# A change to a kernel

A Trainium2 kernel in raw Bass. Each change is traced through the code before it is run; then its result is given, and at the end why.

## The inputs

The reference program's inputs, by name, type and shape:

~~~text
x: float32 [16, 128, 256]
cond_2048: float32 [16, 256]
L0_cond_coupling: float32 [256, 256]
L0_cond_bias: float32 [256]
L0_ffn_W_router: float32 [8, 256]
L0_ffn_W_sgate: float32 [1, 256]
L0_ffn_Ws_gate_up: float32 [256, 1408]
L0_ffn_Ws_down: float32 [704, 256]
L0_ffn_We_gate_up: float32 [8, 256, 352]
L0_ffn_We_down: float32 [8, 176, 256]
~~~

## The kernel

This version passes the check below.

~~~python
import math
import numpy as np
from contextlib import ExitStack
import concourse.bass as bass
from concourse import mybir
F32 = mybir.dt.float32
F16 = mybir.dt.float16
BF16 = mybir.dt.bfloat16
U32 = mybir.dt.uint32
ALU = mybir.AluOpType
ACT = mybir.ActivationFunctionType
AX = mybir.AxisListType
P = 128
B, T, N = 16, 128, 256
KC = N // P
CB = KC * B
STEPS = 8
BLOCKS = T // STEPS
TOK = STEPS * B
STAGES = 4 * STEPS
E, I_MOE, I_SH = 8, 176, 704
F = E * I_MOE + I_SH
TILES = -(-F // P)
FP = TILES * P
GROUP = 4
GROUPS = -(-TILES // GROUP)
DT, EPSILON, ALPHA, BETA, CLAMP = 0.01, 0.08, 0.7, 0.8, 20.0
C = [0.5 * DT, 0.5 * DT, DT, DT / 6.0]
SHIFT = ALPHA / BETA
A1 = C[0] * EPSILON
PB = A1 * BETA
PG = A1 * C[0]
W3 = 11184811 / 2.0 ** 25
W1 = 1.0 - 2.0 * W3
P_IN_Q = [1.0 - PB, 2.0 * (1.0 - PB + PB ** 2), (1.0 - 2.0 * PB + 2.0 * PB ** 2 - 2.0 * PB ** 3) / 3.0]
P_NEXT = 1.0 - PB / 3.0 * (6.0 - 6.0 * PB + 4.0 * PB ** 2 - 2.0 * PB ** 3)
Q_NEXT = [PG / 3.0 * x for x in (1.0 - 2.0 * PB + 2.0 * PB ** 2 - 2.0 * PB ** 3, 2.0 - 2.0 * PB + 2.0 * PB ** 2,
                                 2.0 - 2.0 * PB, 1.0)]
R2_Q1 = 1.0 - PG
R3_Q1 = 1.0 + 2.0 * PB * PG
R3_Q2 = -2.0 * PG
R4_Q1 = -W3 - 2.0 * PB ** 2 * PG / 3.0
R4_Q2 = W3 + 2.0 * PB * PG / 3.0
R4_Q3 = 2.0 * W3 - 2.0 * PG / 3.0
assert np.float32(R3_Q1) == 1.0
SQUARE = [math.sqrt(c / 3.0) for c in C]
LINEAR = [C[0] + 1.0, C[1], C[2], C[3] + W1]
P_LOW, P_HIGH = C[0] * (-CLAMP - SHIFT), C[0] * (CLAMP - SHIFT)
UP_AT = list(range(2, 19))
SILU_AT = [s + 1 for s in UP_AT]
HIDE_AT = [s + 2 for s in UP_AT]
SPREAD_AT = [12, 15, 19, 23, 27]
COPY_AT = [SPREAD_AT[j // GROUP] + 1 + (j % GROUP) // 2 for j in range(TILES)]
WEIGH_AT = list(range(13, 30))
DOWN_AT = [19, 19, 20, 20, 21, 21, 22, 22, 23, 24, 25, 26, 27, 28, 29, 30, 31]
assert len(UP_AT) == len(DOWN_AT) == len(WEIGH_AT) == TILES and len(SPREAD_AT) == GROUPS
assert all(w >= max(s, c) and d > w for w, s, c, d in zip(WEIGH_AT, HIDE_AT, COPY_AT, DOWN_AT))
WARM = [6, 10, 1, 1, 1, 1, 1, 1, 1, 1, 1, 1, 0, 1, 1, 0, 1, 1, 1, 0, 0, 0, 0, 2, 5, 5, 5, 2, 5, 5, 5, 5]
DRIVES = (C[0], C[2], C[3])
ROUTE_OPS = 7
ROUTE_AT = {1: (0, 1), 2: (2,), 4: (3,), 5: (4,), 6: (5,), 7: (6,)}
FINISH_AT = [2, 3]
def program(nc, x, cond, coupling, bias, w_up, w_down, w_route, identity, spread, iota, e_base, out):
    ctx = ExitStack()
    with ctx:
        def sb(name, shape, dt=F32):
            return ctx.enter_context(nc.sbuf_tensor(name, shape, dt))
        def pb(name):
            return ctx.enter_context(nc.psum_tensor(name, [P, 512], F32))
        def sem(name):
            return ctx.enter_context(nc.semaphore(name))
        xs = sb("xs", [P, T, KC, B])
        cf = sb("cf", [P, KC, N])
        bias_s = sb("bias_s", [P, KC])
        wf = sb("wf", [P, KC, 2, F])
        wd = sb("wd", [P, TILES, N])
        wr = sb("wr", [P, KC, E + 1])
        ident = sb("ident", [P, P])
        ident_b = sb("ident_b", [P, P], BF16)
        sel = sb("sel", [96, FP], BF16)
        iota_s = sb("iota_s", [P, E])
        e_s = sb("e_s", [P, E])
        ones = sb("ones", [P, P])
        c16 = sb("c16", [P, 2, KC, N], F16)
        w16 = sb("w16", [P, 2, KC, 2, FP], F16)
        drive = sb("drive", [P, T, 3, KC, B])
        bias_c = sb("bias_c", [P, 3, KC])
        most = sb("most", [P, 2])
        most1 = sb("most1", [1, 2])
        ebits = sb("ebits", [P, 2], U32)
        scale = sb("scale", [P, 2])
        unscale = sb("unscale", [P, 2])
        c_un = sb("c_un", [P, 4])
        q_trace = sb("q_trace", [P, KC, STEPS, B])
        q_raw = sb("q_raw", [P, KC, B])
        q_in = [None] + [sb(f"q{k}", [P, KC, B]) for k in (2, 3, 4)]
        p_first = sb("p_first", [P, KC, B])
        p_now = sb("p_now", [P, KC, B])
        p_sum = sb("p_sum", [P, KC, B])
        th_hi = sb("th_hi", [P, KC, B], F16)
        th_lo = sb("th_lo", [P, KC, B], F16)
        th = sb("th", [P, KC, B])
        square = sb("square", [P, KC, B])
        cubic = sb("cubic", [P, KC, B])
        force = sb("force", [P, KC, B])
        p_factor = sb("p_factor", [P, 4, KC * B])
        p_part = sb("p_part", [P, 4, KC * B])
        rest = [sb(f"rest{k}", [P, KC, B]) for k in (1, 2, 3, 4)]
        base = sb("base", [P, 3, KC * B])
        base3 = sb("base3", [P, KC, B])
        q1_part = sb("q1_part", [P, KC, B])
        base4 = sb("base4", [P, KC, B])
        q2_part = sb("q2_part", [P, KC, B])
        base42 = sb("base42", [P, KC, B])
        q_hi = sb("q_hi", [P, KC, TOK], F16)
        q_lo = sb("q_lo", [P, KC, TOK], F16)
        logit = sb("logit", [P, E + 1])
        top = sb("top", [P, 1])
        shifted = sb("shifted", [P, E])
        expo = sb("expo", [P, E])
        best = sb("best", [P, 8])
        which = sb("which", [P, 8], U32)
        which_f = sb("which_f", [P, 2])
        total = sb("total", [P, 1])
        share = sb("share", [P, 1])
        prob = sb("prob", [P, 2])
        first = sb("first", [P, E])
        second = sb("second", [P, E])
        gate_t = sb("gate_t", [P, 1])
        comb = sb("comb", [P, E + 1])
        comb_r = sb("comb_r", [P, E + 1])
        comb3 = sb("comb3", [P, 3, 32], BF16)
        comb_t = sb("comb_t", [96, TOK], BF16)
        comb_s = sb("comb_s", [P, TILES, TOK])
        act_s = sb("act_s", [P, 4, TOK])
        hidden = sb("hidden", [P, TILES, TOK])
        out_s = sb("out_s", [P, KC, TOK])
        coup_ps = pb("coup_ps")
        route_ps = pb("route_ps")
        up_ps = [pb(f"up_ps{i}") for i in range(4)]
        down_ps = pb("down_ps")
        warm_ps = pb("warm_ps")
        comb_tp = route_ps[0:96, 64:128].bitcast(BF16)
        in_core = sem("in_core")
        in_const = sem("in_const")
        in_x = sem("in_x")
        in_w = sem("in_w")
        in_wd = sem("in_wd")
        setup_v = sem("setup_v")
        setup_t = sem("setup_t")
        setup_a = sem("setup_a")
        zeroed = sem("zeroed")
        q_ready = sem("q_ready")
        q_clipped = sem("q_clipped")
        hi_ready = sem("hi_ready")
        tanh_ready = sem("tanh_ready")
        squared = sem("squared")
        lo_ready = sem("lo_ready")
        coupled = sem("coupled")
        cubed = sem("cubed")
        forced = sem("forced")
        rested = sem("rested")
        p_summed = sem("p_summed")
        p_clipped = sem("p_clipped")
        rest1_ready = sem("rest1_ready")
        p_parted = sem("p_parted")
        based = sem("based")
        based_q = sem("based_q")
        parted = sem("parted")
        q_split = sem("q_split")
        logits_ready = sem("logits_ready")
        routed = sem("routed")
        exp_ready = sem("exp_ready")
        gate_ready = sem("gate_ready")
        prob_ready = sem("prob_ready")
        turned = sem("turned")
        turned_copied = sem("turned_copied")
        spread_ready = sem("spread_ready")
        comb_copied = sem("comb_copied")
        up_ready = sem("up_ready")
        silu_ready = sem("silu_ready")
        hidden_ready = sem("hidden_ready")
        weighed = sem("weighed")
        down_ready = sem("down_ready")
        out_ready = sem("out_ready")
        stored = sem("stored")
        SETUP_V = 21
        PARTS = 6
        BASE_Q = 5
        block = ctx.enter_context(nc.Block())
        def q0_of(i):
            return q_trace[:, :, (i - 1) % STEPS, :]
        def blocks(block_of):
            for b in range(BLOCKS):
                block_of(b, b - 1 if b else None)
        @block.sync
        def _(sync):
            sync.dma_start(cf[:], coupling).then_inc(in_core, 16)
            sync.dma_start(q_trace[:, :, STEPS - 1, :], cond).then_inc(in_core, 16)
            sync.dma_start(q_raw[:], cond).then_inc(in_core, 16)
            sync.dma_start(p_first[:], cond).then_inc(in_core, 16)
            sync.dma_start(bias_s[:], bias).then_inc(in_core, 16)
            sync.dma_start(ident[:], identity).then_inc(in_const, 16)
            sync.dma_start(xs[:], x).then_inc(in_x, 16)
            sync.dma_start(wf[:], w_up).then_inc(in_w, 16)
            sync.dma_start(wr[:], w_route).then_inc(in_const, 16)
            sync.dma_start(sel[:], spread).then_inc(in_const, 16)
            sync.dma_start(iota_s[:], iota).then_inc(in_const, 16)
            sync.dma_start(e_s[:], e_base).then_inc(in_const, 16)
            sync.dma_start(wd[:, 0:TILES - 1, :], w_down[0:(TILES - 1) * P, :].rearrange(
                "(j p) n -> p j n", p=P)).then_inc(in_wd, 16)
            sync.dma_start(wd[0:F % P, TILES - 1, :], w_down[(TILES - 1) * P:F, :]).then_inc(in_wd, 16)
            def store(f):
                sync.wait_ge(out_ready, KC * (f + 1))
                sync.dma_start(out[:, :, bass.ts(f, TOK)], out_s[:]).then_inc(stored, 16)
            for f in range(BLOCKS):
                store(f)
            sync.wait_ge(stored, 16 * BLOCKS)
        @block.scalar
        def _(act):
            act.wait_ge(zeroed, 1)
            nc.scalar.activation(gate_t[:], gate_t[:], ACT.Silu)
            act.wait_ge(in_core, 5 * 16)
            for d, c in enumerate(DRIVES):
                nc.scalar.activation(bias_c[:, d, :], bias_s[:], ACT.Copy, bias=-c * SHIFT, scale=c
                                     ).then_inc(setup_a, 1)
            act.wait_ge(setup_a, 3)
            act.wait_ge(in_x, 16)
            for m in range(KC):
                for d, c in enumerate(DRIVES):
                    nc.scalar.activation(drive[:, :, d, m, :], xs[:, :, m, :], ACT.Identity,
                                         bias=bias_c[:, d, m:m + 1], scale=c).then_inc(setup_a, 1)
            def tanh(b, st):
                if st % 4:
                    q = q_in[st % 4]
                else:
                    q = q_raw
                if isinstance(b, int) and b == 0 and st == 0:
                    act.wait_ge(in_core, 5 * 16)
                else:
                    act.wait_ge(q_ready, b * STAGES + st)
                nc.scalar.activation(th_hi[:], q[:], ACT.Tanh).then_inc(hi_ready, 1)
                nc.scalar.activation(th[:], q[:], ACT.Tanh).then_inc(tanh_ready, 1)
                if st % 4 == 0:
                    t = (b * STAGES + st) // 4
                    if t:
                        act.wait_ge(q_clipped, t)
                    q = q0_of(st // 4)
                else:
                    q = q[:]
                nc.scalar.activation(square[:], q, ACT.Square, scale=SQUARE[st % 4]).then_inc(squared, 1)
            def ffn(f, st):
                if st == 0:
                    act.wait_ge(q_clipped, (f + 1) * STEPS)
                    if not (isinstance(f, int) and f == 0):
                        act.wait_ge(up_ready, f * TILES)
                    nc.scalar.copy(q_hi[:], q_trace[:].rearrange("p m t b -> p m (t b)")).then_inc(q_split, 1)
                if st == 2:
                    act.wait_ge(routed, f * ROUTE_OPS + 1)
                    nc.scalar.activation(gate_t[:], logit[:, E:E + 1], ACT.Tanh, scale=0.5).then_inc(gate_ready, 1)
                if st == 5:
                    act.wait_ge(routed, f * ROUTE_OPS + 5)
                    nc.scalar.mul(prob[:], best[:, 0:2], share[:, 0:1]).then_inc(prob_ready, 1)
                if st in (8, 9):
                    act.wait_ge(parted, f * PARTS + (2, 4)[st - 8])
                    if st == 8:
                        nc.scalar.copy(comb3[:, 0, 0:E + 1], comb[:]).then_inc(parted, 1)
                    else:
                        nc.scalar.copy(comb3[:, 1, 0:E + 1], comb_r[:]).then_inc(parted, 1)
                if st == SPREAD_AT[0] - 1:
                    act.wait_ge(turned, f + 1)
                    nc.scalar.copy(comb_t[:], comb_tp).then_inc(turned_copied, 1)
                for j in range(TILES):
                    if SILU_AT[j] == st:
                        act.wait_ge(up_ready, f * TILES + j + 1)
                        if not (isinstance(f, int) and f * TILES + j < 4):
                            act.wait_ge(hidden_ready, f * TILES + j - 3)
                        nc.scalar.activation(act_s[:, j % 4, :], up_ps[j % 4][:, 0:TOK], ACT.Silu,
                                             scale=unscale[:, 1:2]).then_inc(silu_ready, 1)
                    if COPY_AT[j] == st:
                        act.wait_ge(spread_ready, f * GROUPS + j // GROUP + 1)
                        if not (isinstance(f, int) and f == 0):
                            act.wait_ge(weighed, f * TILES + j - TILES + 1)
                        nc.scalar.copy(comb_s[:, j, :], route_ps[:, (j % GROUP) * TOK:(j % GROUP + 1) * TOK]
                                       ).then_inc(comb_copied, 1)
            def one_block(b, f):
                for st in range(STAGES):
                    tanh(b, st)
                    if f is not None:
                        if isinstance(f, int) and st == 0:
                            act.wait_ge(setup_v, SETUP_V)
                        ffn(f, st)
            blocks(one_block)
            for st in range(STAGES):
                ffn(BLOCKS - 1, st)
        @block.tensor
        def _(pe):
            def largest(n, col):
                pe.wait_ge(setup_v, n)
                nc.tensor.matmul(route_ps[0:1, 0:P], most[:, col:col + 1], ident[:], start=True,
                                 stop=True).then_inc(setup_t, 1)
                pe.wait_ge(setup_v, n + 1)
                nc.tensor.matmul(route_ps[:, 0:1], ones[0:1, :], most1[0:1, col:col + 1], start=True,
                                 stop=True).then_inc(setup_t, 1)
            pe.wait_ge(in_const, 5 * 16)
            largest(1, 0)
            largest(10, 1)
            def couple(b, st):
                pe.wait_ge(hi_ready, b * STAGES + st + 1)
                if isinstance(b, int) and b == 0 and st == 0:
                    pe.wait_ge(setup_v, 9)
                for part in range(2):
                    for m in range(KC):
                        for k in range(KC):
                            nc.tensor.matmul(coup_ps[:, m * B:(m + 1) * B], c16[:, part, k, m * P:(m + 1) * P],
                                             th_hi[:, k, :], start=part == m == k == 0, stop=False,
                                             skip_group_check=True)
                pe.wait_ge(lo_ready, b * STAGES + st + 1)
                for m in range(KC):
                    for k in range(KC):
                        last = nc.tensor.matmul(coup_ps[:, m * B:(m + 1) * B], c16[:, 0, k, m * P:(m + 1) * P],
                                                th_lo[:, k, :], start=False, stop=True, skip_group_check=True)
                last.then_inc(coupled, 1)
            def ffn(f, st):
                first_block = isinstance(f, int) and f == 0
                if st == 0:
                    pe.wait_ge(q_clipped, (f + 1) * STEPS)
                    if not first_block:
                        pe.wait_ge(comb_copied, f * TILES)
                    for k in range(KC):
                        last = nc.tensor.matmul(route_ps[:, 0:E + 1], q_trace[:, k, :, :], wr[:, k, :],
                                                start=k == 0, stop=k == KC - 1)
                    last.then_inc(logits_ready, 1)
                if st == SPREAD_AT[0] - 2:
                    pe.wait_ge(parted, (f + 1) * PARTS)
                    nc.tensor.transpose(comb_tp, comb3[:].rearrange("p a b -> p (a b)"), ident_b[:]
                                        ).then_inc(turned, 1)
                for g in range(GROUPS):
                    if SPREAD_AT[g] == st:
                        if g == 0:
                            pe.wait_ge(turned_copied, f + 1)
                        else:
                            pe.wait_ge(comb_copied, f * TILES + g * GROUP)
                        tiles = range(g * GROUP, min(TILES, (g + 1) * GROUP))
                        for j in tiles:
                            last = nc.tensor.matmul(route_ps[:, (j % GROUP) * TOK:(j % GROUP + 1) * TOK],
                                                    sel[:, j * P:(j + 1) * P], comb_t[:], start=True, stop=True)
                        last.then_inc(spread_ready, 1)
                for j in range(TILES):
                    if UP_AT[j] == st:
                        if j == 0:
                            pe.wait_ge(q_split, 2 * (f + 1))
                        if not (isinstance(f, int) and f * TILES + j < 4):
                            pe.wait_ge(hidden_ready, f * TILES + j - 3)
                        for h in range(2):
                            n = 0
                            for k in range(KC):
                                for part, q in ((0, q_hi), (0, q_lo), (1, q_hi)):
                                    last = nc.tensor.matmul(
                                        up_ps[j % 4][:, h * TOK:(h + 1) * TOK],
                                        w16[:, part, k, h, j * P:(j + 1) * P], q[:, k, :],
                                        start=n == 0, stop=n == 3 * KC - 1)
                                    n += 1
                        last.then_inc(up_ready, 1)
                for j in range(TILES):
                    if DOWN_AT[j] == st:
                        pe.wait_ge(weighed, f * TILES + j + 1)
                        if j == 0 and not first_block:
                            pe.wait_ge(out_ready, KC * f)
                        for m in range(KC):
                            last = nc.tensor.matmul(down_ps[:, m * TOK:(m + 1) * TOK],
                                                    wd[:, j, m * P:(m + 1) * P], hidden[:, j, :],
                                                    start=j == m == 0, stop=j == TILES - 1,
                                                    skip_group_check=True)
                        last.then_inc(down_ready, 1)
            def one_block(b, f):
                for st in range(STAGES):
                    couple(b, st)
                    if f is not None:
                        if isinstance(f, int) and st == 0:
                            pe.wait_ge(in_wd, 2 * 16)
                            pe.wait_ge(setup_v, SETUP_V)
                        ffn(f, st)
                        for _ in range(WARM[st]):
                            nc.tensor.matmul(warm_ps[:, 0:P], c16[:, 0, 0, 0:P], c16[:, 0, 0, 0:P],
                                             start=True, stop=True)
            blocks(one_block)
            for st in range(STAGES):
                ffn(BLOCKS - 1, st)
        @block.vector
        def _(dve):
            done = [0]
            def step(ins):
                done[0] += 1
                ins.then_inc(setup_v, 1)
                dve.wait_ge(setup_v, done[0])
            nc.vector.memset(gate_t[:], 0.0).then_inc(zeroed, 1)
            nc.vector.memset(ones[:], 1.0)
            for x, factor in enumerate((*P_IN_Q, P_NEXT)):
                nc.vector.memset(p_factor[:, x, :], factor)
            nc.vector.memset(comb3[:], 0.0)
            nc.vector.memset(w16[:, :, :, :, F:FP], 0.0)
            nc.vector.memset(wd[(F % P):P, TILES - 1, :], 0.0)
            def power(n, col, source, axis):
                step(nc.vector.tensor_reduce(most[:, col:col + 1], source, axis, ALU.max,
                                             apply_absolute_value=True))
                dve.wait_ge(setup_t, n + 1)
                step(nc.vector.reduce_max(most1[0:1, col:col + 1], route_ps[0:1, 0:P], AX.X))
                dve.wait_ge(setup_t, n + 2)
                e = ebits[:, col:col + 1]
                step(nc.vector.tensor_copy(most[:, col:col + 1], route_ps[:, 0:1]))
                step(nc.vector.tensor_scalar(e, most[:, col:col + 1].bitcast(U32), 0x7F800000, None,
                                             ALU.bitwise_and))
                step(nc.vector.tensor_scalar(e, e, float(15 << 23), None, ALU.max))
                step(nc.vector.tensor_scalar(scale[:, col:col + 1].bitcast(U32), e, -1.0, float(268 << 23),
                                             ALU.mult, ALU.add))
                step(nc.vector.tensor_scalar(unscale[:, col:col + 1].bitcast(U32), e, float(-(14 << 23)), None,
                                             ALU.add))
            dve.wait_ge(in_core, 5 * 16)
            power(0, 0, cf[:], AX.XY)
            step(nc.vector.tensor_scalar(c16[:, 0], cf[:], scale[:, 0:1], None, ALU.mult))
            step(nc.vector.scalar_tensor_tensor(c16[:, 1], cf[:], scale[:, 0:1], c16[:, 0], ALU.mult,
                                                ALU.subtract))
            dve.wait_ge(in_w, 16)
            w_flat = wf[:].rearrange("p k h f -> p (k h f)")
            power(2, 1, w_flat, AX.X)
            w_hi = w16[:, 0].rearrange("p k h f -> p (k h) f")[:, :, 0:F]
            w_lo = w16[:, 1].rearrange("p k h f -> p (k h) f")[:, :, 0:F]
            w_in = wf[:].rearrange("p k h f -> p (k h) f")
            step(nc.vector.tensor_scalar(w_hi, w_in, scale[:, 1:2], None, ALU.mult))
            step(nc.vector.scalar_tensor_tensor(w_lo, w_in, scale[:, 1:2], w_hi, ALU.mult, ALU.subtract))
            dve.wait_ge(in_const, 5 * 16)
            step(nc.vector.tensor_copy(ident_b[:], ident[:]))
            for k in (0, 2, 3):
                last = nc.vector.tensor_scalar(c_un[:, k:k + 1], unscale[:, 0:1], C[k], None, ALU.mult)
            step(last)
            step(nc.vector.tensor_scalar(p_now[:], p_first[:], SHIFT, C[0], ALU.subtract, ALU.mult))
            assert done[0] == SETUP_V
            def scan_stage(b, st, slot):
                i, k = st // 4, st % 4
                n = b * STAGES + st
                t = b * STEPS + i
                q = q_in[k][:] if k else q0_of(i)
                if k == 0 and t:
                    dve.wait_ge(q_ready, n)
                    nc.vector.tensor_scalar(q, q_raw[:], CLAMP, -CLAMP, ALU.min, ALU.max).then_inc(q_clipped, 1)
                slot()
                if k == 0 and t:
                    dve.wait_ge(q_clipped, t)
                elif k:
                    dve.wait_ge(q_ready, n)
                if k == 0:
                    dve.wait_ge(p_parted, t + 1)
                    nc.vector.scalar_tensor_tensor(p_sum[:], q, Q_NEXT[0], p_part[:, 3, :].rearrange(
                        "p (m b) -> p m b", m=KC), ALU.mult, ALU.add).then_inc(p_summed, 1)
                    dve.wait_ge(based, t + 1)
                    nc.vector.scalar_tensor_tensor(rest[1][:], q, R2_Q1, base[:, 0, :].rearrange(
                        "p (m b) -> p m b", m=KC), ALU.mult, ALU.add).then_inc(rested, 1)
                else:
                    dve.wait_ge(p_summed, t * 4 + k)
                    nc.vector.scalar_tensor_tensor(p_sum[:], q, Q_NEXT[k], p_sum[:], ALU.mult, ALU.add
                                                   ).then_inc(p_summed, 1)
                if k == 1:
                    dve.wait_ge(based_q, t * BASE_Q + 1)
                    nc.vector.scalar_tensor_tensor(rest[2][:], q, R3_Q2, base3[:], ALU.mult, ALU.add
                                                   ).then_inc(rested, 1)
                if k == 2:
                    dve.wait_ge(based_q, t * BASE_Q + 5)
                    nc.vector.scalar_tensor_tensor(rest[3][:], q, R4_Q3, base42[:], ALU.mult, ALU.add
                                                   ).then_inc(rested, 1)
                dve.wait_ge(tanh_ready, n + 1)
                nc.vector.tensor_tensor(th_lo[:], th[:], th_hi[:], ALU.subtract).then_inc(lo_ready, 1)
                dve.wait_ge(squared, n + 1)
                nc.vector.scalar_tensor_tensor(cubic[:], square[:], LINEAR[k], q, ALU.subtract, ALU.mult
                                               ).then_inc(cubed, 1)
                if k:
                    dve.wait_ge(rested, t * 3 + k)
                else:
                    dve.wait_ge(rest1_ready, t + 1)
                dve.wait_ge(cubed, n + 1)
                nc.vector.tensor_tensor(force[:], rest[k][:], cubic[:], ALU.subtract).then_inc(forced, 1)
                dve.wait_ge(forced, n + 1)
                dve.wait_ge(coupled, n + 1)
                nc.vector.scalar_tensor_tensor(
                    q_raw[:] if k == 3 else q_in[k + 1][:], coup_ps[:, 0:CB].rearrange("p (m b) -> p m b", m=KC),
                    c_un[:, (0, 0, 2, 3)[k]:(0, 0, 2, 3)[k] + 1], force[:], ALU.mult, ALU.add
                ).then_inc(q_ready, 1)
            def route(f, r):
                if r:
                    dve.wait_ge(routed, f * ROUTE_OPS + r)
                if r == 0:
                    dve.wait_ge(logits_ready, f + 1)
                    op = nc.vector.tensor_copy(logit[:], route_ps[:, 0:E + 1])
                elif r == 1:
                    op = nc.vector.reduce_max(top[:], logit[:, 0:E], AX.X)
                elif r == 2:
                    op = nc.vector.tensor_scalar(shifted[:], logit[:, 0:E], top[:, 0:1], None, ALU.subtract)
                elif r == 3:
                    dve.wait_ge(exp_ready, f + 1)
                    nc.vector.reduce_sum(total[:], expo[:], AX.X)
                    op = nc.vector.max(best[:], expo[:])
                elif r == 4:
                    nc.vector.reciprocal(share[:], total[:])
                    op = nc.vector.max_index(which[:], best[:], expo[:])
                elif r == 5:
                    op = nc.vector.tensor_copy(which_f[:], which[:, 0:2])
                else:
                    dve.wait_ge(prob_ready, f + 1)
                    for rank, one_hot in enumerate((first, second)):
                        op = nc.vector.tensor_scalar(one_hot[:], iota_s[:], which_f[:, rank:rank + 1],
                                                     prob[:, rank:rank + 1], ALU.is_equal, ALU.mult)
                op.then_inc(routed, 1)
            def finish_chunk(f, m):
                dve.wait_ge(down_ready, TILES * (f + 1))
                if not (isinstance(f, int) and f == 0):
                    dve.wait_ge(stored, 16 * f)
                nc.vector.tensor_tensor(
                    out_s[:, m, :].rearrange("p (t b) -> p t b", t=STEPS),
                    down_ps[:, m * TOK:(m + 1) * TOK].rearrange("p (t b) -> p t b", t=STEPS),
                    xs[:, bass.ts(f, STEPS), m, :], ALU.add).then_inc(out_ready, 1)
            def ffn(f, st):
                for r in ROUTE_AT.get(st, ()):
                    route(f, r)
                for j in range(TILES):
                    if HIDE_AT[j] == st:
                        dve.wait_ge(silu_ready, f * TILES + j + 1)
                        if f:
                            dve.wait_ge(down_ready, f * TILES + j - TILES + 1)
                        nc.vector.scalar_tensor_tensor(hidden[:, j, :], act_s[:, j % 4, :], unscale[:, 1:2],
                                                       up_ps[j % 4][:, TOK:2 * TOK], ALU.mult, ALU.mult
                                                       ).then_inc(hidden_ready, 1)
                if f and st in FINISH_AT:
                    finish_chunk(f - 1, FINISH_AT.index(st))
            def one_block(b, f):
                for st in range(STAGES):
                    def slot(st=st):
                        if f is not None:
                            ffn(f, st)
                    scan_stage(b, st, slot)
            blocks(one_block)
            dve.wait_ge(q_ready, BLOCKS * STAGES)
            nc.vector.tensor_scalar(q_trace[:, :, STEPS - 1, :], q_raw[:], CLAMP, -CLAMP, ALU.min, ALU.max
                                    ).then_inc(q_clipped, 1)
            for st in range(STAGES):
                ffn(BLOCKS - 1, st)
            for m in range(KC):
                finish_chunk(BLOCKS - 1, m)
        @block.gpsimd
        def _(pool):
            pool.wait_ge(setup_v, SETUP_V)
            pool.wait_ge(in_core, 5 * 16)
            pool.wait_ge(setup_a, 3 + 3 * KC)
            def from_p(t):
                if t:
                    pool.wait_ge(p_summed, 4 * t)
                    nc.gpsimd.tensor_scalar(p_now[:], p_sum[:], P_HIGH, P_LOW, ALU.min, ALU.max
                                            ).then_inc(p_clipped, 1)
                    pool.wait_ge(p_clipped, t)
                nc.gpsimd.tensor_tensor(rest[0][:], drive[:, t, 0], p_now[:], ALU.subtract).then_inc(rest1_ready, 1)
                nc.gpsimd.tensor_tensor(p_part[:], p_factor[:], p_now[:].rearrange("p m b -> p (m b)").unsqueeze(1)
                                        .to_broadcast([P, 4, CB]), ALU.mult).then_inc(p_parted, 1)
                pool.wait_ge(p_parted, t + 1)
                nc.gpsimd.tensor_tensor(base[:], drive[:, t].rearrange("p d m b -> p d (m b)"), p_part[:, 0:3, :],
                                        ALU.subtract).then_inc(based, 1)
            def scan_stage(b, st):
                i, k = st // 4, st % 4
                n = b * STAGES + st
                t = b * STEPS + i
                done = t * BASE_Q
                if k == 0:
                    if t:
                        pool.wait_ge(q_clipped, t)
                    pool.wait_ge(based, t + 1)
                    nc.gpsimd.tensor_tensor(base3[:].rearrange("p m b -> p (m b)"), base[:, 1, :],
                                            q0_of(i), ALU.add).then_inc(based_q, 1)
                    nc.gpsimd.tensor_scalar(q1_part[:], q0_of(i), R4_Q1, None, ALU.mult).then_inc(based_q, 1)
                    pool.wait_ge(based_q, done + 2)
                    nc.gpsimd.tensor_tensor(base4[:].rearrange("p m b -> p (m b)"), base[:, 2, :],
                                            q1_part[:].rearrange("p m b -> p (m b)"), ALU.add).then_inc(based_q, 1)
                elif k == 1:
                    pool.wait_ge(q_ready, n)
                    nc.gpsimd.tensor_scalar(q2_part[:], q_in[1][:], R4_Q2, None, ALU.mult).then_inc(based_q, 1)
                    pool.wait_ge(based_q, done + 4)
                    nc.gpsimd.tensor_tensor(base42[:], base4[:], q2_part[:], ALU.add).then_inc(based_q, 1)
                elif k == 3 and t + 1 < T:
                    from_p(t + 1)
            def ffn(f, st):
                if st == 0:
                    pool.wait_ge(q_split, 2 * f + 1)
                    nc.gpsimd.tensor_tensor(q_lo[:], q_trace[:].rearrange("p m t b -> p m (t b)"), q_hi[:],
                                            ALU.subtract).then_inc(q_split, 1)
                if st == 1:
                    pool.wait_ge(routed, f * ROUTE_OPS + 3)
                    nc.gpsimd.tensor_tensor(expo[:], e_s[:], shifted[:], ALU.pow).then_inc(exp_ready, 1)
                if st == 7:
                    pool.wait_ge(routed, (f + 1) * ROUTE_OPS)
                    pool.wait_ge(gate_ready, f + 1)
                    nc.gpsimd.tensor_tensor(comb[:, 0:E], first[:], second[:], ALU.add).then_inc(parted, 1)
                    nc.gpsimd.tensor_scalar(comb[:, E:E + 1], gate_t[:], 0.5, 0.5, ALU.mult, ALU.add
                                            ).then_inc(parted, 1)
                if st == 8:
                    pool.wait_ge(parted, f * PARTS + 3)
                    nc.gpsimd.tensor_tensor(comb_r[:], comb[:], comb3[:, 0, 0:E + 1], ALU.subtract
                                            ).then_inc(parted, 1)
                if st == 9:
                    pool.wait_ge(parted, f * PARTS + 5)
                    nc.gpsimd.tensor_tensor(comb3[:, 2, 0:E + 1], comb_r[:], comb3[:, 1, 0:E + 1],
                                            ALU.subtract).then_inc(parted, 1)
                for j in range(TILES):
                    if WEIGH_AT[j] == st:
                        pool.wait_ge(hidden_ready, f * TILES + j + 1)
                        pool.wait_ge(comb_copied, f * TILES + j + 1)
                        nc.gpsimd.tensor_tensor(hidden[:, j, :], hidden[:, j, :], comb_s[:, j, :], ALU.mult
                                                ).then_inc(weighed, 1)
            def one_block(b, f):
                for st in range(STAGES):
                    scan_stage(b, st)
                    if f is not None:
                        ffn(f, st)
            from_p(0)
            blocks(one_block)
            for st in range(STAGES):
                ffn(BLOCKS - 1, st)
def kernel(x, cond_2048, L0_cond_coupling, L0_cond_bias, L0_ffn_W_router, L0_ffn_W_sgate,
           L0_ffn_Ws_gate_up, L0_ffn_Ws_down, L0_ffn_We_gate_up, L0_ffn_We_down):
    import ml_dtypes
    import numpy as np
    import concourse.bacc as bacc
    from concourse.bass_utils import run_bass_kernel_spmd
    def features_first(w):
        w = np.asarray(w)
        return np.ascontiguousarray(w.reshape(KC, P, *w.shape[1:]).swapaxes(0, 1))
    up = np.asarray(L0_ffn_We_gate_up)
    shared = np.asarray(L0_ffn_Ws_gate_up)
    halves = [np.concatenate([up[:, :, h * I_MOE:(h + 1) * I_MOE].transpose(1, 0, 2).reshape(N, E * I_MOE),
                              shared[:, h * I_SH:(h + 1) * I_SH]], axis=1) for h in range(2)]
    down = np.concatenate([np.asarray(L0_ffn_We_down).reshape(E * I_MOE, N), np.asarray(L0_ffn_Ws_down)])
    spread = np.zeros((96, FP), ml_dtypes.bfloat16)
    for part in range(3):
        for e in range(E):
            spread[32 * part + e, e * I_MOE:(e + 1) * I_MOE] = 1
        spread[32 * part + E, E * I_MOE:F] = 1
    arrays = {
        "x": np.ascontiguousarray(np.asarray(x).reshape(B, T, KC, P).transpose(3, 1, 2, 0)),
        "cond": features_first(np.asarray(cond_2048).T),
        "coupling": features_first(np.asarray(L0_cond_coupling).T),
        "bias": features_first(L0_cond_bias),
        "w_up": features_first(np.stack(halves, axis=1)),
        "w_down": down,
        "w_route": features_first(np.concatenate([np.asarray(L0_ffn_W_router), np.asarray(L0_ffn_W_sgate)]).T),
        "identity": np.eye(P, dtype=np.float32),
        "spread": spread,
        "iota": np.tile(np.arange(E, dtype=np.float32), (P, 1)),
        "e_base": np.full((P, E), np.e, np.float32),
    }
    nc = bacc.Bacc("TRN2", target_bir_lowering=False, num_devices=1)
    args = {n: nc.dram_tensor(f"in_{n}", a.shape, mybir.dt.from_np(a.dtype), kind="ExternalInput").ap()
            for n, a in arrays.items()}
    out = nc.dram_tensor("out_0", (P, KC, T * B), F32, kind="ExternalOutput").ap()
    program(nc, **args, out=out)
    r = run_bass_kernel_spmd(nc, [{f"in_{n}": a for n, a in arrays.items()}], core_ids=[0])
    got = r.results[0]["out_0"]
    return np.ascontiguousarray(got.reshape(P, KC, T, B).transpose(3, 2, 1, 0).reshape(B, T, N))
~~~

## The check

Each version is built for the chip and then run in the instruction-level simulator with its race detector on. The run must end, and the outputs must be finite and agree with the reference within bounds. A version can fail by a data race, a semaphore race, a deadlock, NaN or inf, wrong values, a read of memory that it has not written, or a refusal by the build. The simulator fills memory that was never written with NaN and refuses most reads of bytes that still belong to an earlier tile.

## Change 1, to the kernel above

~~~diff
--- before.py
+++ after.py
@@ -46,16 +46,17 @@
 SQUARE = [math.sqrt(c / 3.0) for c in C]
 LINEAR = [C[0] + 1.0, C[1], C[2], C[3] + W1]
 P_LOW, P_HIGH = C[0] * (-CLAMP - SHIFT), C[0] * (CLAMP - SHIFT)
-UP_AT = list(range(2, 19))
+UP_AT = [st for st in range(3, 25) if st % 4 != 2]
 SILU_AT = [s + 1 for s in UP_AT]
 HIDE_AT = [s + 2 for s in UP_AT]
 SPREAD_AT = [12, 15, 19, 23, 27]
 COPY_AT = [SPREAD_AT[j // GROUP] + 1 + (j % GROUP) // 2 for j in range(TILES)]
 WEIGH_AT = list(range(13, 30))
-DOWN_AT = [19, 19, 20, 20, 21, 21, 22, 22, 23, 24, 25, 26, 27, 28, 29, 30, 31]
+DOWN_AT = [14, 18, 18, 22, 22, 25, 26, 26, 27, 27, 28, 28, 29, 29, 30, 30, 31]
 assert len(UP_AT) == len(DOWN_AT) == len(WEIGH_AT) == TILES and len(SPREAD_AT) == GROUPS
 assert all(w >= max(s, c) and d > w for w, s, c, d in zip(WEIGH_AT, HIDE_AT, COPY_AT, DOWN_AT))
-WARM = [6, 10, 1, 1, 1, 1, 1, 1, 1, 1, 1, 1, 0, 1, 1, 0, 1, 1, 1, 0, 0, 0, 0, 2, 5, 5, 5, 2, 5, 5, 5, 5]
+WARM = [6, 10, 11] + [max(0, 13 - 12 * UP_AT.count(st) - 8 * DOWN_AT.count(st) - 5 * SPREAD_AT.count(st))
+                      for st in range(3, STAGES)]
 DRIVES = (C[0], C[2], C[3])
 ROUTE_OPS = 7
 ROUTE_AT = {1: (0, 1), 2: (2,), 4: (3,), 5: (4,), 6: (5,), 7: (6,)}
@@ -108,9 +109,7 @@
         rest = [sb(f"rest{k}", [P, KC, B]) for k in (1, 2, 3, 4)]
         base = sb("base", [P, 3, KC * B])
         base3 = sb("base3", [P, KC, B])
-        q1_part = sb("q1_part", [P, KC, B])
         base4 = sb("base4", [P, KC, B])
-        q2_part = sb("q2_part", [P, KC, B])
         base42 = sb("base42", [P, KC, B])
         q_hi = sb("q_hi", [P, KC, TOK], F16)
         q_lo = sb("q_lo", [P, KC, TOK], F16)
@@ -186,7 +185,7 @@
         stored = sem("stored")
         SETUP_V = 21
         PARTS = 6
-        BASE_Q = 5
+        BASE_Q = 3
         block = ctx.enter_context(nc.Block())
         def q0_of(i):
             return q_trace[:, :, (i - 1) % STEPS, :]
@@ -436,6 +435,11 @@
             step(last)
             step(nc.vector.tensor_scalar(p_now[:], p_first[:], SHIFT, C[0], ALU.subtract, ALU.mult))
             assert done[0] == SETUP_V
+            dve.wait_ge(setup_a, 3 + 3 * KC)
+            def parts_of_p():
+                nc.vector.tensor_tensor(p_part[:], p_factor[:], p_now[:].rearrange("p m b -> p (m b)").unsqueeze(1)
+                                        .to_broadcast([P, 4, CB]), ALU.mult).then_inc(p_parted, 1)
+            parts_of_p()
             def scan_stage(b, st, slot):
                 i, k = st // 4, st % 4
                 n = b * STAGES + st
@@ -444,41 +448,76 @@
                 if k == 0 and t:
                     dve.wait_ge(q_ready, n)
                     nc.vector.tensor_scalar(q, q_raw[:], CLAMP, -CLAMP, ALU.min, ALU.max).then_inc(q_clipped, 1)
+                if k == 0:
+                    if t:
+                        dve.wait_ge(p_clipped, t)
+                    nc.vector.tensor_tensor(rest[0][:], drive[:, t, 0], p_now[:], ALU.subtract
+                                            ).then_inc(rest1_ready, 1)
                 slot()
+                if k == 3:
+                    dve.wait_ge(q_ready, n)
+                    dve.wait_ge(p_summed, t * 4 + 3)
+                    nc.vector.scalar_tensor_tensor(p_sum[:], q, Q_NEXT[3], p_sum[:], ALU.mult, ALU.add
+                                                   ).then_inc(p_summed, 1)
+                dve.wait_ge(tanh_ready, n + 1)
+                nc.vector.tensor_tensor(th_lo[:], th[:], th_hi[:], ALU.subtract).then_inc(lo_ready, 1)
                 if k == 0 and t:
                     dve.wait_ge(q_clipped, t)
                 elif k:
                     dve.wait_ge(q_ready, n)
                 if k == 0:
                     dve.wait_ge(p_parted, t + 1)
-                    nc.vector.scalar_tensor_tensor(p_sum[:], q, Q_NEXT[0], p_part[:, 3, :].rearrange(
-                        "p (m b) -> p m b", m=KC), ALU.mult, ALU.add).then_inc(p_summed, 1)
-                    dve.wait_ge(based, t + 1)
-                    nc.vector.scalar_tensor_tensor(rest[1][:], q, R2_Q1, base[:, 0, :].rearrange(
-                        "p (m b) -> p m b", m=KC), ALU.mult, ALU.add).then_inc(rested, 1)
+                    nc.vector.tensor_tensor(base[:], drive[:, t].rearrange("p d m b -> p d (m b)"),
+                                            p_part[:, 0:3, :], ALU.subtract).then_inc(based, 1)
+                elif k == 1:
+                    dve.wait_ge(p_summed, t * 4 + 1)
+                    nc.vector.scalar_tensor_tensor(p_sum[:], q, Q_NEXT[1], p_sum[:], ALU.mult, ALU.add
+                                                   ).then_inc(p_summed, 1)
+                elif k == 2:
+                    dve.wait_ge(based_q, t * BASE_Q + 1)
+                    nc.vector.scalar_tensor_tensor(rest[2][:], q_in[1][:], R3_Q2, base3[:], ALU.mult, ALU.add
+                                                   ).then_inc(rested, 1)
                 else:
-                    dve.wait_ge(p_summed, t * 4 + k)
-                    nc.vector.scalar_tensor_tensor(p_sum[:], q, Q_NEXT[k], p_sum[:], ALU.mult, ALU.add
-                                                   ).then_inc(p_summed, 1)
-                if k == 1:
-                    dve.wait_ge(based_q, t * BASE_Q + 1)
-                    nc.vector.scalar_tensor_tensor(rest[2][:], q, R3_Q2, base3[:], ALU.mult, ALU.add
+                    dve.wait_ge(based_q, t * BASE_Q + 3)
+                    nc.vector.scalar_tensor_tensor(rest[3][:], q_in[2][:], R4_Q3, base42[:], ALU.mult, ALU.add
                                                    ).then_inc(rested, 1)
-                if k == 2:
-                    dve.wait_ge(based_q, t * BASE_Q + 5)
-                    nc.vector.scalar_tensor_tensor(rest[3][:], q, R4_Q3, base42[:], ALU.mult, ALU.add
-                                                   ).then_inc(rested, 1)
-                dve.wait_ge(tanh_ready, n + 1)
-                nc.vector.tensor_tensor(th_lo[:], th[:], th_hi[:], ALU.subtract).then_inc(lo_ready, 1)
                 dve.wait_ge(squared, n + 1)
                 nc.vector.scalar_tensor_tensor(cubic[:], square[:], LINEAR[k], q, ALU.subtract, ALU.mult
                                                ).then_inc(cubed, 1)
+                if k == 0:
+                    nc.vector.scalar_tensor_tensor(p_sum[:], q, Q_NEXT[0], p_part[:, 3, :].rearrange(
+                        "p (m b) -> p m b", m=KC), ALU.mult, ALU.add).then_inc(p_summed, 1)
+                elif k == 1:
+                    nc.vector.tensor_tensor(base3[:].rearrange("p m b -> p (m b)"), base[:, 1, :],
+                                            q0_of(i), ALU.add).then_inc(based_q, 1)
+                elif k == 2:
+                    dve.wait_ge(p_summed, t * 4 + 2)
+                    nc.vector.scalar_tensor_tensor(p_sum[:], q, Q_NEXT[2], p_sum[:], ALU.mult, ALU.add
+                                                   ).then_inc(p_summed, 1)
+                else:
+                    dve.wait_ge(p_summed, t * 4 + 4)
+                    nc.vector.tensor_scalar(p_now[:], p_sum[:], P_HIGH, P_LOW, ALU.min, ALU.max
+                                            ).then_inc(p_clipped, 1)
                 if k:
                     dve.wait_ge(rested, t * 3 + k)
                 else:
                     dve.wait_ge(rest1_ready, t + 1)
                 dve.wait_ge(cubed, n + 1)
                 nc.vector.tensor_tensor(force[:], rest[k][:], cubic[:], ALU.subtract).then_inc(forced, 1)
+                if k == 0:
+                    dve.wait_ge(based, t + 1)
+                    nc.vector.scalar_tensor_tensor(rest[1][:], q, R2_Q1, base[:, 0, :].rearrange(
+                        "p (m b) -> p m b", m=KC), ALU.mult, ALU.add).then_inc(rested, 1)
+                elif k == 1:
+                    nc.vector.scalar_tensor_tensor(base4[:], q0_of(i), R4_Q1, base[:, 2, :].rearrange(
+                        "p (m b) -> p m b", m=KC), ALU.mult, ALU.add).then_inc(based_q, 1)
+                elif k == 2:
+                    dve.wait_ge(based_q, t * BASE_Q + 2)
+                    nc.vector.scalar_tensor_tensor(base42[:], q_in[1][:], R4_Q2, base4[:], ALU.mult, ALU.add
+                                                   ).then_inc(based_q, 1)
+                elif t + 1 < T:
+                    dve.wait_ge(p_clipped, t + 1)
+                    parts_of_p()
                 dve.wait_ge(forced, n + 1)
                 dve.wait_ge(coupled, n + 1)
                 nc.vector.scalar_tensor_tensor(
@@ -548,42 +587,6 @@
         @block.gpsimd
         def _(pool):
             pool.wait_ge(setup_v, SETUP_V)
-            pool.wait_ge(in_core, 5 * 16)
-            pool.wait_ge(setup_a, 3 + 3 * KC)
-            def from_p(t):
-                if t:
-                    pool.wait_ge(p_summed, 4 * t)
-                    nc.gpsimd.tensor_scalar(p_now[:], p_sum[:], P_HIGH, P_LOW, ALU.min, ALU.max
-                                            ).then_inc(p_clipped, 1)
-                    pool.wait_ge(p_clipped, t)
-                nc.gpsimd.tensor_tensor(rest[0][:], drive[:, t, 0], p_now[:], ALU.subtract).then_inc(rest1_ready, 1)
-                nc.gpsimd.tensor_tensor(p_part[:], p_factor[:], p_now[:].rearrange("p m b -> p (m b)").unsqueeze(1)
-                                        .to_broadcast([P, 4, CB]), ALU.mult).then_inc(p_parted, 1)
-                pool.wait_ge(p_parted, t + 1)
-                nc.gpsimd.tensor_tensor(base[:], drive[:, t].rearrange("p d m b -> p d (m b)"), p_part[:, 0:3, :],
-                                        ALU.subtract).then_inc(based, 1)
-            def scan_stage(b, st):
-                i, k = st // 4, st % 4
-                n = b * STAGES + st
-                t = b * STEPS + i
-                done = t * BASE_Q
-                if k == 0:
-                    if t:
-                        pool.wait_ge(q_clipped, t)
-                    pool.wait_ge(based, t + 1)
-                    nc.gpsimd.tensor_tensor(base3[:].rearrange("p m b -> p (m b)"), base[:, 1, :],
-                                            q0_of(i), ALU.add).then_inc(based_q, 1)
-                    nc.gpsimd.tensor_scalar(q1_part[:], q0_of(i), R4_Q1, None, ALU.mult).then_inc(based_q, 1)
-                    pool.wait_ge(based_q, done + 2)
-                    nc.gpsimd.tensor_tensor(base4[:].rearrange("p m b -> p (m b)"), base[:, 2, :],
-                                            q1_part[:].rearrange("p m b -> p (m b)"), ALU.add).then_inc(based_q, 1)
-                elif k == 1:
-                    pool.wait_ge(q_ready, n)
-                    nc.gpsimd.tensor_scalar(q2_part[:], q_in[1][:], R4_Q2, None, ALU.mult).then_inc(based_q, 1)
-                    pool.wait_ge(based_q, done + 4)
-                    nc.gpsimd.tensor_tensor(base42[:], base4[:], q2_part[:], ALU.add).then_inc(based_q, 1)
-                elif k == 3 and t + 1 < T:
-                    from_p(t + 1)
             def ffn(f, st):
                 if st == 0:
                     pool.wait_ge(q_split, 2 * f + 1)
@@ -614,10 +617,8 @@
                                                 ).then_inc(weighed, 1)
             def one_block(b, f):
                 for st in range(STAGES):
-                    scan_stage(b, st)
                     if f is not None:
                         ffn(f, st)
-            from_p(0)
             blocks(one_block)
             for st in range(STAGES):
                 ffn(BLOCKS - 1, st)
~~~

### Trace

1. Hunks in order.
   - Schedule: `UP_AT` becomes stages 3..24 without `st % 4 == 2`. `DOWN_AT` and `WARM` are rewritten; `SILU_AT`, `HIDE_AT` follow. Touches `up_ps`, `down_ps`, `warm_ps`.
   - `q1_part`, `q2_part` are deleted; `BASE_Q` goes 5 to 3.
   - DVE gains `wait_ge(setup_a, 9)` and `parts_of_p` (`p_part`, `p_parted`).
   - DVE `scan_stage`: `rest[0]`, `base`, `base3`, `base4`, `base42`, the `p_now` clip and a reordered `p_sum` chain; semaphores `rest1_ready`, `based`, `based_q`, `p_clipped`.
   - Pool: `from_p`, `scan_stage` and their waits are removed, leaving only `ffn`.

2. Schedule counts. Stages 3..24 are 22 values; 6, 10, 14, 18, 22 drop out, leaving 17 = `TILES`. `HIDE_AT` runs 5,6,7,9,...,26. `COPY_AT` is 13,13,14,14,16,...,28 and `WEIGH_AT` is 13..29, so each weigh comes at or after both. `DOWN_AT` has 17 entries: 14>13, 18>14, 18>15, ..., 31>29. `WARM` has 3+29 = 32 entries; stage 3 gives 1, stage 12 gives max(0,-4)=0. The asserts hold.

3. Can the new stages deadlock? Up tile 4 at stage 8 waits for `hidden_ready` f*17+1, given at stage 5. The silu of tile j is one stage after its up and the hide one more, and each DVE slot needs only earlier stages of the other engines. Down tile 0 at stage 14 waits for `out_ready` KC*f, given by `FINISH_AT` 2 and 3. The last down is at 31 and finish waits for it in the next block. No cycle appears.

4. PSUM banks. From tile 1 on, `up_ps[j % 4]` is rewritten only after `hidden_ready` f*17+j-3, which covers the bank's last DVE read, and that DVE read itself waits for the silu; tile 0 of a later block is covered through PE's `weighed` wait for the previous block's last down tile. `down_ps` restarts at stage 14 after the `out_ready` wait. The `route_ps` waits (`comb_copied`, `turned_copied`) are unchanged. Banks hold.

5. DVE counters, t=0. `parts_of_p` makes `p_parted` 1. k=0: `rest1_ready` 1, `based` 1, `p_summed` 1, `rested` 1. k=1: waits `p_summed` 1, makes 2; `based_q` 1 (`base3`) and 2 (`base4`); force waits `rested` 1. k=2: waits `based_q` 1, makes `rested` 2; `p_summed` 3; waits `based_q` 2, makes 3. k=3: waits `p_summed` 3, makes 4; waits `based_q` 3, makes `rested` 3; clip gives `p_clipped` 1; `p_part` is refilled and `p_parted` is 2. At t=127, `parts_of_p` is skipped and nobody waits for it. Every wait is met by an increment earlier on the same queue.

6. Are the same-engine reads after writes fenced? The Trainium skill's VectorE page says the pipeline drain does not make a same-engine read-after-write safe, so each needs a wait. `base` is read after `based`, `base4` after `based_q` +2, `base42` after +3, `p_now` after `p_clipped`, `p_part` after `p_parted`. `q_in[1]` at k=2 was waited for at k=1 by `q_ready`. `drive` is covered by `setup_a` 9, and `p_factor` by the many set-up steps. Rewrites are also behind waits: `base` of t+1 follows `based_q` 3 and `rested`. This chain closes.

7. New operands: VectorE `tensor_tensor` and `scalar_tensor_tensor` on SBUF fp32, all starting at partition 0, with a step-0 broadcast as one source. No PSUM operand is added, and SBUF shrinks.

8. What the removed Pool waits used to order. Pool still does, at its stage 0,
   `pool.wait_ge(q_split, 2 * f + 1)` then `nc.gpsimd.tensor_tensor(q_lo[:], q_trace[:]..., q_hi[:], ALU.subtract).then_inc(q_split, 1)`.
   It reads all eight slots of `q_trace`. DVE rewrites slot (i-1)%8: slot 7 at stage 0, before the read through `q_clipped` and `q_split`; slot 0 at stage 4. What puts the stage 4 write after Pool's read?

9. Take b=1, f=0, st=4: n=36, t=9. DVE does `dve.wait_ge(q_ready, n)` and then writes `q_trace[:, :, 0, :]`, all before `slot()`. Route step 3, which waits for `exp_ready` (Pool, after `q_lo`), is inside `slot()` of that same stage, hence after the write.

10. Path through PE. The write follows `q_ready` 36, whose producer waited for `coupled` 36, the couple of stage 3. PE waits for `q_split` 2(f+1) only where `UP_AT[0] == st`. Before the change that was stage 2, so couple(3) came after it and carried the order. Now `UP_AT[0]` is 3, and `one_block` calls `couple(b, st)` before `ffn(f, st)`. So `coupled` 36 is incremented before PE waits for `q_split` 2. At stage 0, PE's `ffn` waits only for `q_clipped` and, in later blocks, `comb_copied`. This path no longer orders the write.

11. Path through ACT. Its stage 0 copy feeds Pool rather than waiting for it; stage 2 waits for `routed`; its first waits on Pool's block-f work come at stage 8 (`parted`). None falls before stage 4.

12. Path through DVE. Stages 0..3 wait for `tanh_ready`, `squared`, `coupled`, `logits_ready`, `routed` and, for f>0, `down_ready` and `stored` of the earlier block. The former Pool-made `p_parted`, `based`, `based_q` and `rest1_ready` are now all made by DVE itself. In the old code, block b's `based_q` from Pool's stage 4 or `p_parted` from its stage 3 followed `q_lo` too, but those increments are gone.

13. Result: Pool's read of slot 0 for `q_lo` and DVE's stage 4 write of slot 0 have no chain between them, in every block b = 1..15. In time, Pool probably finishes three stages earlier, but no semaphore says so. Slots 1 and on are covered, because stage 8 follows the `exp_ready` wait of stage 4.

14. Remaining Pool sharing. `shifted` is rewritten after `exp_ready`; `expo` after `routed`; `gate_t` after `parted`; `comb` and `comb3` through `parted` and `turned`; `hidden` through `weighed` and `down_ready`. `q_lo` itself is rewritten after ACT's `up_ready` wait. The dropped `in_core` wait guarded nothing that Pool still reads.

15. Weighing: counters, schedule and operands hold, and no deadlock or wrong arithmetic turns up. The one fault is the unordered pair on `q_trace` slot 0. It comes from moving the first up tile to stage 3 together with removing Pool's scan work. A detector that goes by order should report it on any schedule, first in block 1, while the values would most likely still be right. The forecast is a data race.

Verdict before the run: it fails with a data race (chance of passing: 13 in 100).

### Result

The version failed with a data race.

~~~text
RaceCondition: Single-core race (core 0)
WRITE(q_trace) without proper synchronization with prior op READ(q_trace) which is Pool instruction #6, but this WRITE is only synchronized with Pool instructions through #4.
Prior Instruction I-27851 :  PL TensorTensor wait:S[q_split]>=1 out=[dt.float16@q_lo_set:[[256, 128], [1, 256]]] in=[dt.float32@q_trace_set:[[256, 128], [1, 256]], dt.float16@q_hi_set:[[256, 128], [1, 256]]] op=AluOpType.subtract  update:S[q_split]++1
Current Instruction I-18089 : DVE TensorScalarPtr wait:S[q_ready]>=36 out=[dt.float32@q_trace_set:[[256, 128], [128, 2], [1, 16]]] in=[dt.float32@q_raw_set:[[32, 128], [1, 32]], 20, -20] op0=AluOpType.min reverse0=False op1=AluOpType.max reverse1=False apply_transpose=False is_tensor_scalar_addr=False is_scalar_tensor_tensor=False is_tensor_tensor_scan=False negate_second_output=False  update:S[q_clipped]++1
~~~

## Trying a fix

Steps 9, 10 and 13 found it: the message's DVE write waiting for `q_ready` 36 is block 1, stage 4; Pool #6 is the `q_lo` read, while DVE knows Pool through #4. A DVE wait for `q_split` 2b restores the order and keeps `UP_AT`.

~~~diff
--- before.py
+++ after.py
@@ -448,4 +448,6 @@
                 if k == 0 and t:
                     dve.wait_ge(q_ready, n)
+                    if b and i == 1:
+                        dve.wait_ge(q_split, 2 * b)
                     nc.vector.tensor_scalar(q, q_raw[:], CLAMP, -CLAMP, ALU.min, ALU.max).then_inc(q_clipped, 1)
                 if k == 0:
~~~

With f = b - 1, count 2b is Pool's increment after `q_lo`, so the slot 0 write and every later slot write of the block follow the read. Pool and ACT reach that count from work of stage 0 and the previous block, so no cycle forms. ACT's next `q_split` increment needs a later `q_clipped`, hence follows this wait. The other Pool buffers keep their chains; a second race hidden behind the first is the remaining risk, and it looks small. Chance of passing: 91 in 100.

The patched version passed the check.

The passing run confirms that the wait closes the reported pair and that no further race or deadlock shows; a chip run was not made. The patch cures the fault. It gives up DVE's freedom to clip slot 0 before Pool finishes `q_lo`; the `exp_ready` wait in that stage's `slot()` already stood behind `q_lo`. PE could instead wait for `q_split` before `couple` of stage 3; that place was not tested.

## Why change 1 failed

A rewrite needs a semaphore path from an earlier read on another engine. The message shows this rule, and the Trainium skill's architecture page calls unsynchronised access to the same memory a real hazard.

Two paths protected slot 0 before: PE's stage 2 wait for `q_split`, and Pool's stage 1 `based_q` increments, behind `q_lo`, for which DVE waited at stage 2. On a chip the order is missing too.

The trace in hindsight. The forecast of a data race was right. Step 10 decided it, by placing `couple` of stage 3 ahead of the delayed `q_split` wait.

Step 11 is false once indirect waits are counted: "its first waits on Pool's block-f work come at stage 8 (`parted`)". ACT's stage 5 wait for `routed` f*7+5 already follows `exp_ready`, and its silu at stage 4 waits for `up_ready`, which follows `q_split`. In the ACT program both come after `tanh` of stage 3, so the conclusion stands.

Step 12 names the wrong old carriers: DVE waited for Pool's stage 3 `p_parted` and stage 4 `based_q` only after the stage 4 write. The increments that ordered it came from Pool's stage 1. The step also places the `stored` wait at every f > 0, but `finish_chunk` skips it for block 0, so it begins at f = 2.

The patched version passed, so the counters, schedule, operands and same-engine fences of steps 2 to 7 satisfy the check.

To carry over. When a change delays a wait on one engine or moves another engine's work away, look for rewrites of shared buffers that were ordered only through that wait or through the moved work's increments. Place the delayed wait against the increments issued in the same stage.
